# A change to a kernel

A Trainium2 kernel in raw Bass. Each change is traced through the code before it is run; then its result is given, and at the end why.

## The inputs

From the reference program:

~~~python
kernel_name = 'mk_cond_resid_d4_seqx_r8_6dbbe5'
~~~

The reference program's inputs, by name, type and shape:

~~~text
x: float32 [32, 32, 256]
cond_2048: float32 [32, 256]
L0_cond_coupling: float32 [256, 256]
L0_cond_bias: float32 [256]
L1_cond_W_ih: float32 [256, 768]
L1_cond_W_hh: float32 [256, 768]
L1_cond_b_ih: float32 [768]
L1_cond_b_hh: float32 [768]
L3_cond_rms_weight: float32 [256]
L3_cond_Wk: float32 [256, 256]
L3_cond_Wo: float32 [256, 256]
L3_cond_ln_gamma: float32 [256]
L3_cond_ln_beta: float32 [256]
~~~

## The kernel

This version passes the check below.

~~~python
from contextlib import ExitStack
import numpy as np
import concourse.bass as bass
from concourse import mybir
F32 = mybir.dt.float32
BF16 = mybir.dt.bfloat16
F16 = mybir.dt.float16
I32 = mybir.dt.int32
ALU = mybir.AluOpType
ACT = mybir.ActivationFunctionType
AX_X = mybir.AxisListType.X
P = 128
B, T, N = 32, 32, 256
R = N // P
J = 4
W = R * B
TILES = B // 4
FIRST = 3
HALFWAY = 14
PEEL = 3
NBLK = 8
EPS = 1e-6
DT, EPSN, ALPHA, BETA, CLAMP = 0.01, 0.08, 0.7, 0.8, 20.0
C = 0.5 * DT
SHIFT = ALPHA / BETA
def stage_coefficients():
    e = np.eye(5)
    p, q1, q2, q3, q4 = e
    a = EPSN * C
    p2 = p + a * (q1 - BETA * p)
    p3 = p + a * (q2 - BETA * p2)
    p4 = p + 2 * a * (q3 - BETA * p3)
    pn = p + a / 3 * ((q1 - BETA * p) + 2 * (q2 - BETA * p2) + 2 * (q3 - BETA * p3) + (q4 - BETA * p4))
    l3 = q1 - C * p2
    l4 = (q1 - 2 * C * p3) / 2
    lf = (-q1 + q2 + 2 * q3 + q4) / 3 - C / 3 * p4
    return l3, l4, lf, pn
L3C, L4C, LFC, PNC = (tuple(float(v) for v in x) for x in stage_coefficients())
PU = 2 * PNC[4]
K_ID, K_FEAT, K_IND, K_BD, K_HALF, K_END = 0, 128, 130, 162, 178, 182
def constants():
    k = np.zeros((P, K_END), np.float32)
    k[:, K_ID:K_ID + P] = np.eye(P)
    p = np.arange(P)
    for r in range(R):
        k[:, K_FEAT + r] = -(P * r + p)
    k[p, K_IND + (p // T) * NBLK + (p % T) // (T // NBLK)] = 1
    k[p, K_BD + p // NBLK] = 1
    k[:, K_HALF:K_HALF + 4] = -0.5
    bsel = np.zeros((P, P), np.float32)
    for part in range(3):
        for j in range(J):
            for s in range(2):
                bsel[32 * part + 2 * j + s, 32 * j:32 * j + 32] = 1
    return k, bsel
def build(nc, x, cond, cond_t, coup_t, l0_bias, w_ih, w_hh, gate_b, rms_w, wk_t, wo_t, gamma, beta, konst, kbsel, out):
    with ExitStack() as ctx:
        def sb(name, shape, dt=F32):
            return ctx.enter_context(nc.sbuf_tensor(name, shape, dt))
        def ps(name, shape, dt=F32):
            return ctx.enter_context(nc.psum_tensor(name, shape, dt))
        def sem(name):
            return ctx.enter_context(nc.semaphore(name))
        kon = sb("kon", [P, K_END])
        bselw = sb("bselw", [P, P])
        bselb = sb("bselb", [P, P], BF16)
        coup = sb("coup", [P, R, N])
        condT = sb("condT", [P, W])
        x3 = sb("x3", [P, TILES, N])
        xT = sb("xT", [P, T, W])
        drv = sb("drv", [P, T, W])
        drv3 = sb("drv3", [P, T, W])
        lb = sb("lb", [P, R])
        dbias = sb("dbias", [P, 2, R])
        q1raw = sb("q1raw", [P, W])
        q1 = sb("q1", [P, W])
        q2 = sb("q2", [P, W])
        q3 = sb("q3", [P, W])
        q4h = sb("q4h", [P, W])
        pu = sb("pu", [P, W])
        pn = sb("pn", [P, 2, W])
        psum_acc = sb("pacc", [P, 3, W])
        t_full = sb("t_full", [P, W])
        sq = sb("sq", [P, W])
        g3 = sb("g3", [P, W])
        base = sb("base", [P, W])
        gp = sb("gp", [P, 3, W])
        gpf = sb("gpf", [P, W])
        z = sb("z", [P, 3, W])
        zf = sb("zf", [P, W])
        lin3 = sb("lin3", [P, W])
        lin4 = sb("lin4", [P, 2, W])
        linf = sb("linf", [P, 3, W])
        q1f = sb("q1f", [P, W])
        wih = sb("wih", [P, R, J, 192])
        whh = sb("whh", [P, R, J, 192])
        bsrc = sb("bsrc", [8, N])
        bres = sb("bres", [8, N])
        bprt = sb("bprt", [8, N], BF16)
        bmov = sb("bmov", [P, N], BF16)
        x1 = sb("x1", [P, 2, W])
        hT = sb("hT", [P, W])
        hB = sb("hB", [P, W])
        rz = sb("rz", [P, 2, 64])
        zg = sb("zg", [P, 64])
        zc = sb("zc", [P, 64])
        rn = sb("rn", [P, 64])
        pre = sb("pre", [P, 64])
        ng = sb("ng", [P, 64])
        un = sb("un", [P, 64])
        zh = sb("zh", [P, 64])
        x2 = sb("x2", [P, R, B, T])
        gridn = sb("gridn", [P, 64])
        gridx = sb("gridx", [P, 64])
        ixb = sb("ixb", [P, B * N])
        dist = sb("dist", [P, R, N])
        hat = sb("hat", [P, B * R * N])
        wkT = sb("wkT", [P, 2, N])
        woT = sb("woT", [P, 2, N])
        rmsb = sb("rmsb", [P, N])
        qvb = sb("qvb", [P, N])
        qk = sb("qk", [P, N])
        gam = sb("gam", [P, N])
        bet = sb("bet", [P, N])
        x3b = drv[:, :, :].rearrange("p t w -> p (t w)").rearrange("p (g n) -> p g n", g=TILES)
        blk = sb("blk", [P, 2, N])
        blkT = sb("blkT", [P, 2, 2, P])
        junk = sb("junk", [P, 2, 2, N])
        ss = sb("ss", [P, 2])
        ms = sb("ms", [P, 2])
        sc = sb("sc", [P, 2])
        rs = sb("rs", [P, 2])
        score = sb("score", [P, 2, 32])
        soft = sb("soft", [P, 2, 4, 32])
        mx = sb("mx", [P, 2, 3, 4])
        attc = sb("attc", [P, 2, 32])
        attw = sb("attw", [P, 2, 4 * P])
        val = sb("val", [P, 2, N])
        st6 = sb("st6", [P, TILES, 6])
        mv = sb("mv", [P, TILES, 2])
        rstd = sb("rstd", [P, TILES])
        vare = sb("vare", [P, TILES])
        nmean = sb("nmean", [P, TILES])
        nbias = sb("nbias", [P, TILES])
        nrm = xT[:, :, :].rearrange("p t w -> p (t w)").rearrange("p (g n) -> p g n", g=TILES)
        yout = drv3[:, :, :].rearrange("p t w -> p (t w)").rearrange("p (g n) -> p g n", g=TILES)
        p_l0 = ps("p_l0", [P, 512])
        p_gru = [ps(f"p_gru{i}", [P, 512]) for i in range(2)]
        p_x = ps("p_x", [P, 512])
        p_x3 = ps("p_x3", [P, 4, 2, N])
        scratch = nc.dram_tensor("grid_scratch", [B, N], F32, kind="Internal").ap()
        ident = kon[:, K_ID:K_ID + P]
        ld_coup, ld_cond, ld_kon = sem("ld_coup"), sem("ld_cond"), sem("ld_kon")
        ld_grid, ld_ih, ld_hh, ld_bias, ld_att, ld_kb = sem("ld_grid"), sem("ld_ih"), sem("ld_hh"), sem("ld_bias"), sem("ld_att"), sem("ld_kb")
        ld_first, ld_x, ld_ix = sem("ld_first"), sem("ld_x"), sem("ld_ix")
        zeroed, grid_step, grid_ready, grid_out = sem("zeroed"), sem("grid_step"), sem("grid_ready"), sem("grid_out")
        dbias_ready, drv_ready = sem("dbias_ready"), sem("drv_ready")
        part_ready, rest_ready, bias_ready, bias_act, qk_ready = sem("part_ready"), sem("rest_ready"), sem("bias_ready"), sem("bias_act"), sem("qk_ready")
        q_ready, q_kept, clipped, t_ready = sem("q_ready"), sem("q_kept"), sem("clipped"), sem("t_ready")
        sq_ready, g3_ready, base_ready, coupled = sem("sq_ready"), sem("g3_ready"), sem("base_ready"), sem("coupled")
        lin_done, p_ready = sem("lin_done"), sem("p_ready")
        sp2_ready, sp3_ready, sp4_ready, spf_ready = sem("sp2_ready"), sem("sp3_ready"), sem("sp4_ready"), sem("spf_ready")
        z2_ready, z3_ready, z4_ready, zf_ready, q1f_ready, lfa_ready = (
            sem("z2_ready"), sem("z3_ready"), sem("z4_ready"), sem("zf_ready"), sem("q1f_ready"), sem("lfa_ready"))
        x1_ready, x2_ready, x2_last, zh_ready = sem("x1_ready"), sem("x2_ready"), sem("x2_last"), sem("zh_ready")
        gate_psum, rz_ready, zg_ready, zc_ready, n_ready = sem("gate_psum"), sem("rz_ready"), sem("zg_ready"), sem("zc_ready"), sem("n_ready")
        rn_ready, pre_ready, un_ready, hB_ready, hT_ready = (
            sem("rn_ready"), sem("pre_ready"), sem("un_ready"), sem("hB_ready"), sem("hT_ready"))
        dist_ready, hat_ready = sem("dist_ready"), sem("hat_ready")
        x3_psum, x3_act, x3_dve, x3b_ready = sem("x3_psum"), sem("x3_act"), sem("x3_dve"), sem("x3b_ready")
        blk_psum, blk_ready, blkT_psum, blkT_ready = sem("blk_psum"), sem("blk_ready"), sem("blkT_psum"), sem("blkT_ready")
        key_psum, val_psum, val_ready, ss_ready, sc_ready, ms_ready, rs_ready, score_ready = (
            sem("key_psum"), sem("val_psum"), sem("val_ready"), sem("ss_ready"), sem("sc_ready"), sem("ms_ready"),
            sem("rs_ready"), sem("score_ready"))
        soft_step, exp_ready, attw_ready, y_psum = sem("soft_step"), sem("exp_ready"), sem("attw_ready"), sem("y_psum")
        stat_done, mv_ready, var_ready, rstd_ready, nbias_ready, nrm_act, nrm_dve, gam_pool, y_pool, y_dve, stored = (
            sem("stat_done"), sem("mv_ready"), sem("var_ready"), sem("rstd_ready"), sem("nbias_ready"), sem("nrm_act"), sem("nrm_dve"),
            sem("gam_pool"), sem("y_pool"), sem("y_dve"), sem("stored"))
        LIN = ["pa", "l3", "pb", "l4a", "lfb", "l4b", "pc", "lfc", "pd"]
        def lin_count(t, name):
            return len(LIN) * t + LIN.index(name) + 1
        q_of = {1: q1, 2: q2, 3: q3, 4: q4h}
        q_psum = p_x[:, 0:W]
        CUBIC = {1: -C / 3, 2: -C / 3, 3: -C / 3, 4: -2 * C / 9}
        SELF = {1: 1.0, 2: 0.0, 3: 0.0, 4: 2 * LFC[4]}
        SOFT = 7
        block = ctx.enter_context(nc.Block())
        @block.sync
        def _(sp):
            sp.dma_start(coup[:, :, :], coup_t).then_inc(ld_coup, 16)
            sp.dma_start(lb[:, :], l0_bias).then_inc(ld_cond, 16)
            sp.dma_start(xT[:, 0:FIRST, :], x[:, 0:FIRST, :]).then_inc(ld_first, 16)
            sp.dma_start(xT[:, FIRST:T, :], x[:, FIRST:T, :]).then_inc(ld_x, 16)
            sp.dma_start(bsrc[:, :], gate_b).then_inc(ld_bias, 16)
            sp.dma_start(bselw[:, :], kbsel).then_inc(ld_kb, 16)
            sp.dma_start(wih[:, :, :, :], w_ih).then_inc(ld_ih, 16)
            sp.dma_start(whh[:, :, :, :], w_hh).then_inc(ld_hh, 16)
            sp.wait_ge(grid_ready, 1)
            sp.dma_start(scratch.rearrange("b (q f) -> (b q) f", f=64), gridx[:, :]).then_inc(grid_out, 16)
            sp.wait_ge(grid_out, 16)
            flat = scratch.rearrange("b n -> (b n)")
            for h in range(4):
                seg = B * N // 4
                sp.dma_start(ixb[:, seg * h:seg * (h + 1)],
                             flat[seg * h:seg * (h + 1)].partition_broadcast(P)).then_inc(ld_ix, 16)
            sp.dma_start(wkT[:, :, :], wk_t).then_inc(ld_att, 16)
            sp.dma_start(woT[:, :, :], wo_t).then_inc(ld_att, 16)
            sp.dma_start(rmsb[:, :], rms_w.partition_broadcast(P)).then_inc(ld_att, 16)
            sp.dma_start(gam[:, :], gamma.partition_broadcast(P)).then_inc(ld_att, 16)
            sp.dma_start(bet[:, :], beta.partition_broadcast(P)).then_inc(ld_att, 16)
            sp.dma_start(qvb[:, :], cond[1, :].partition_broadcast(P)).then_inc(ld_att, 16)
            for g in (0, 1, 4, 5):
                if g < 2:
                    sp.wait_ge(y_pool, g + 1)
                else:
                    sp.wait_ge(y_dve, g + 1)
                sp.dma_start(out[4 * g:4 * g + 4, :, :].rearrange("b t n -> (b t) n"), yout[:, g, :]).then_inc(stored, 16)
            sp.wait_ge(stored, 16 * TILES)
        @block.scalar
        def _(act):
            act.dma_start(condT[:, :], cond_t).then_inc(ld_cond, 16)
            act.dma_start(kon[:, :], konst).then_inc(ld_kon, 16)
            act.dma_start(gridn[:, :], cond.rearrange("b (q f) -> (b q) f", f=64)).then_inc(ld_grid, 16)
            def scale_p(t, which):
                act.wait_ge(p_ready, t + 1)
                if which == "f":
                    nc.scalar.mul(gpf[:, :], pu[:, :], -PU * LFC[0]).then_inc(spf_ready, 1)
                elif which == 2:
                    nc.scalar.mul(gp[:, 0, :], pu[:, :], PU * C).then_inc(sp2_ready, 1)
                else:
                    nc.scalar.mul(gp[:, 1, :], pu[:, :], -PU * L3C[0]).then_inc(sp3_ready, 1)
                    nc.scalar.mul(gp[:, 2, :], pu[:, :], -PU * L4C[0]).then_inc(sp4_ready, 1)
            def hat_dist(b, r):
                nc.scalar.activation(dist[:, r, :], ixb[:, bass.ds(b * N, N)], ACT.Abs,
                                     bias=kon[:, K_FEAT + r:K_FEAT + r + 1]).then_inc(dist_ready, 1)
            def hat_weight(b, r):
                act.wait_ge(dist_ready, b * R + (r + 1))
                nc.scalar.activation(hat[:, bass.ds(b * R * N + r * N, N)], dist[:, r, :], ACT.Relu,
                                     bias=1.0, scale=-1.0).then_inc(hat_ready, 1)
            def bias_part(n):
                if n == 0:
                    act.wait_ge(zeroed, 2)
                    act.wait_ge(ld_bias, 16)
                    nc.scalar.copy(bmov[0:8, :], bsrc[:, :]).then_inc(part_ready, 1)
                else:
                    act.wait_ge(rest_ready, 1)
                    nc.scalar.copy(bprt[:, :], bres[:, :]).then_inc(part_ready, 1)
                    nc.scalar.copy(bmov[32:40, :], bres[:, :]).then_inc(bias_act, 1)
            def gate_rz(u):
                act.wait_ge(gate_psum, u + 1)
                nc.scalar.activation(rz[:, :, :].rearrange("p g f -> p (g f)"), p_gru[u_parity[0]][:, 64:192],
                                     ACT.Tanh, scale=0.5).then_inc(rz_ready, 1)
                act.wait_ge(rz_ready, u + 1)
                if u + 2 < T:
                    scale_p(u + 2, "f")
                nc.scalar.activation(zg[:, :], rz[:, 1, :], ACT.Copy, bias=0.5, scale=0.5).then_inc(zg_ready, 1)
                nc.scalar.activation(zc[:, :], rz[:, 1, :], ACT.Copy, bias=-0.5, scale=0.5).then_inc(zc_ready, 1)
            def gate_n(u):
                act.wait_ge(pre_ready, u + 1)
                nc.scalar.activation(ng[:, :], pre[:, :], ACT.Tanh).then_inc(n_ready, 1)
            u_parity = [0]
            def step(t, network, gates, hats):
                u_parity[0] = t % 2
                for s in range(1, 5):
                    if network:
                        src = q1raw[:, :] if s == 1 else q_psum
                        scale = 2.0 if s == 4 else 1.0
                        act.wait_ge(q_ready, t * 4 + s)
                        if s > 1:
                            nc.scalar.activation(sq[:, :], src, ACT.Square, scale=scale).then_inc(sq_ready, 1)
                        nc.scalar.activation(t_full[:, :], src, ACT.Tanh, scale=scale).then_inc(t_ready, 1)
                        if s == 1:
                            act.wait_ge(clipped, t + 1)
                            nc.scalar.activation(sq[:, :], q1[:, :], ACT.Square, scale=scale).then_inc(sq_ready, 1)
                    if s == 1:
                        if gates:
                            gate_rz(t - 2)
                        elif network:
                            scale_p(t, "f")
                    if t == 0 and s == 1:
                        bias_part(0)
                    if t == 0 and s == 3:
                        bias_part(1)
                    if s == 4 and t == 0:
                        act.wait_ge(ld_kb, 16)
                        nc.scalar.copy(bselb[:, :], bselw[:, :]).then_inc(bias_act, 1)
                    if s == 2:
                        if gates:
                            gate_n(t - 2)
                        if hats:
                            if t == PEEL:
                                act.wait_ge(ld_ix, 16 * 4)
                            hat_dist(t - PEEL, 0)
                    if s == 3:
                        if hats:
                            hat_weight(t - PEEL, 0)
                            hat_dist(t - PEEL, 1)
                    if s == 4:
                        if hats:
                            hat_weight(t - PEEL, 1)
                        if network and t != T - 1:
                            scale_p(t + 1, 2)
                            scale_p(t + 1, 34)
            scale_p(0, 2)
            scale_p(0, 34)
            for t in range(PEEL):
                step(t, True, t >= 2, False)
            for t in range(PEEL, T):
                step(t, True, True, True)
            def hat_batch(b):
                act.wait_ge(hat_ready, b * R)
                hat_dist(b, 0)
                hat_dist(b, 1)
                hat_weight(b, 0)
                hat_weight(b, 1)
            step(T, False, True, False)
            hat_batch(T - 3)
            act.wait_ge(hat_ready, (T - 2) * R)
            hat_dist(T - 2, 0)
            step(T + 1, False, True, False)
            hat_dist(T - 2, 1)
            hat_weight(T - 2, 0)
            hat_weight(T - 2, 1)
            hat_batch(T - 1)
            def sampled(g):
                act.wait_ge(x3_psum, g + 1)
                nc.scalar.copy(x3[:, g, :], p_x3[:, g % 4, g // 4, :]).then_inc(x3_act, 1)
            def keys(h):
                act.wait_ge(blkT_psum, h + 1)
                nc.scalar.copy(blkT[:, h, :, :].rearrange("p c n -> p (c n)"), p_l0[:, h * N:h * N + N]).then_inc(blkT_ready, 1)
            def squares(h):
                act.wait_ge(key_psum, h + 1)
                nc.scalar.activation(junk[:, h, 0, :], p_gru[h][:, 0:N], ACT.Square, scale=N ** -0.5,
                                     accum_out=ss[:, h:h + 1]).then_inc(ss_ready, 1)
                act.wait_ge(val_psum, h + 1)
                nc.scalar.copy(val[:, h, :], p_gru[1 - h][:, N:2 * N]).then_inc(val_ready, 1)
            def exps(h):
                act.wait_ge(soft_step, SOFT * h + 3)
                nc.scalar.activation(soft[:, h, 2, :], soft[:, h, 1, :], ACT.Exp).then_inc(exp_ready, 1)
            def norms(m):
                act.wait_ge(nbias_ready, m // 2 + 1)
                for g in (2 * m, 2 * m + 1):
                    nc.scalar.activation(nrm[:, g, :], p_x3[:, g % 4, g // 4, :], ACT.Identity, bias=nbias[:, g:g + 1],
                                         scale=rstd[:, g:g + 1]).then_inc(nrm_act, 1)
            def block_sums(h):
                act.wait_ge(blk_psum, h + 1)
                nc.scalar.copy(blk[:, h, :], p_x[:, 0:N]).then_inc(blk_ready, 1)
            sampled(0)
            sampled(2)
            sampled(4)
            block_sums(0)
            keys(0)
            squares(0)
            sampled(6)
            block_sums(1)
            exps(0)
            keys(1)
            squares(1)
            exps(1)
            norms(0)
            norms(2)
            for n, g in enumerate((2, 3, 6, 7)):
                act.wait_ge(y_dve, n + 1)
                act.dma_start(out[4 * g:4 * g + 4, :, :].rearrange("b t n -> (b t) n"), yout[:, g, :]).then_inc(stored, 16)
        @block.tensor
        def _(pe):
            def couple():
                for rm in range(R):
                    for rnn in range(R):
                        for j in range(J):
                            ins = nc.tensor.matmul(p_l0[32 * j:32 * j + 32, 32 * rnn:32 * rnn + 32],
                                                   coup[:, rm, P * rnn + 32 * j:P * rnn + 32 * j + 32], t_full[:, 32 * rm:32 * rm + 32],
                                                   start=rnn == 0 and rm == 0, stop=rm == R - 1, skip_group_check=True)
                return ins
            def gate_bias(par):
                nc.tensor.matmul(p_gru[par][:, 0:N], bselb[:, :], bmov[:, :], start=True, stop=False, skip_group_check=True)
            def gate_x(par, r):
                for j in range(J):
                    nc.tensor.matmul(p_gru[par][32 * j:32 * j + 32, 0:192], x1[:, par, 32 * r:32 * r + 32],
                                     wih[:, r, j, :], start=False, stop=False, skip_group_check=True)
            def gate_h(par, r):
                for j in range(J):
                    ins = nc.tensor.matmul(p_gru[par][32 * j:32 * j + 32, 64:256], hT[:, 32 * r:32 * r + 32],
                                           whh[:, r, j, :], start=False, stop=(r == R - 1),
                                           skip_group_check=True)
                if r == R - 1:
                    ins.then_inc(gate_psum, 1)
            def keep_warm(bank, count):
                for _ in range(count):
                    nc.tensor.matmul(bank, bselb[:, :], bmov[:, :], start=True, stop=True, skip_group_check=True)
            def step(t, network, products, par):
                for s in range(1, 5):
                    if network:
                        pe.wait_ge(t_ready, t * 4 + s)
                        if s > 1:
                            pe.wait_ge(q_kept, t * 3 + (s - 1))
                        couple().then_inc(coupled, 1)
                    if products:
                        if s == 1:
                            gate_bias(par)
                            pe.wait_ge(x1_ready, t)
                            gate_x(par, 0)
                        if s == 2:
                            gate_x(par, 1)
                        if s == 3:
                            pe.wait_ge(hT_ready, t)
                            gate_h(par, 0)
                        if s == 4:
                            gate_h(par, 1)
            pe.wait_ge(ld_coup, 16)
            step(0, True, False, 1)
            pe.wait_ge(bias_ready, 1)
            pe.wait_ge(bias_act, 2)
            pe.wait_ge(ld_ih, 16)
            pe.wait_ge(ld_hh, 16)
            step(1, True, True, 0)
            with pe.Fori(2, T, 2) as t:
                step(t, True, True, 1)
                step(t + 1, True, True, 0)
            step(T, False, True, 1)
            pe.wait_ge(ld_att, 16 * 6)
            pe.wait_ge(q_ready, 4 * T + 1)
            def sample(g):
                pe.wait_ge(hat_ready, (4 * g + 4) * R)
                if g >= 4:
                    pe.wait_ge(x3_dve if g % 2 else x3_act, (g - 4) // 2 + 1)
                for r in range(R):
                    for j in range(J):
                        b = 4 * g + j
                        ins = nc.tensor.matmul(p_x3[32 * j:32 * j + 32, g % 4, g // 4, :], x2[:, r, b, :],
                                               hat[:, (b * R + r) * N:(b * R + r + 1) * N],
                                               start=(r == 0 and g < 4), stop=False, skip_group_check=True)
                    for j in range(J):
                        b = 4 * g + j
                        ins = nc.tensor.matmul(p_x3[32 * j:32 * j + 32, g % 4, g // 4, P * r:P * r + P], x2[:, r, b, :], ident,
                                               start=False, stop=(r == R - 1), skip_group_check=True)
                ins.then_inc(x3_psum, 1)
            def block_sums(h):
                if h == 1:
                    pe.wait_ge(blk_ready, 1)
                for g in range(4 * h, 4 * h + 4):
                    pe.wait_ge(x3_dve if g % 2 else x3_act, g // 2 + 1)
                    j = g % 4
                    ins = nc.tensor.matmul(p_x[32 * j:32 * j + 32, 0:N], kon[:, K_IND:K_IND + 32],
                                           x3[:, g, :], start=True, stop=True, skip_group_check=True)
                ins.then_inc(blk_psum, 1)
            def turn(h):
                pe.wait_ge(blk_ready, h + 1)
                for c in range(2):
                    c0 = (h * 2 + c) * P
                    ins = nc.tensor.transpose(p_l0[:, c0:c0 + P], blk[:, h, P * c:P * c + P], ident)
                ins.then_inc(blkT_psum, 1)
            def keys(h):
                pe.wait_ge(blkT_ready, h + 1)
                if h == 1:
                    pe.wait_ge(val_ready, 1)
                for c in range(2):
                    ins = nc.tensor.matmul(p_gru[h][:, 0:N], blkT[:, h, c, :], wkT[:, c, :], start=(c == 0), stop=(c == 1),
                                           skip_group_check=True)
                ins.then_inc(key_psum, 1)
            def values(h):
                if h == 1:
                    pe.wait_ge(sc_ready, 1)
                for c in range(2):
                    ins = nc.tensor.matmul(p_gru[1 - h][:, N:2 * N], blkT[:, h, c, :], woT[:, c, :], start=(c == 0), stop=(c == 1),
                                           skip_group_check=True)
                ins.then_inc(val_psum, 1)
            def attend(h):
                pe.wait_ge(val_ready, h + 1)
                for g in range(4):
                    if g % 2 == 0:
                        pe.wait_ge(attw_ready, 2 * h + g // 2 + 1)
                    if h == 1:
                        pe.wait_ge(nrm_act if g < 2 else nrm_dve, g % 2 + 1)
                    nc.tensor.matmul(p_x3[:, g, h, :], attw[:, h, P * g:P * g + P], val[:, h, :], start=False, stop=True,
                                     skip_group_check=True).then_inc(y_psum, 1)
            keep_warm(p_x3[:, 3, 0, :], 5)
            pe.wait_ge(ld_kon, 16)
            pe.wait_ge(x2_ready, T - 1)
            pe.wait_ge(x2_last, 1)
            for g in range(5):
                sample(g)
            block_sums(0)
            sample(5)
            turn(0)
            sample(6)
            keys(0)
            values(0)
            sample(7)
            block_sums(1)
            turn(1)
            keep_warm(p_x[:, 0:N], 4)
            keys(1)
            attend(0)
            values(1)
            keep_warm(p_l0[:, 0:N], 12)
            attend(1)
        @block.gpsimd
        def _(pool):
            nc.gpsimd.memset(bmov[:, :], 0.0).then_inc(zeroed, 1)
            nc.gpsimd.memset(score[:, :, :], 0.0).then_inc(zeroed, 1)
            pool.wait_ge(ld_grid, 16)
            nc.gpsimd.tensor_scalar(gridn[:, :], gridn[:, :], 1.0, 0.5 * (N - 1), ALU.add, ALU.mult).then_inc(grid_step, 1)
            pool.wait_ge(grid_step, 1)
            nc.gpsimd.tensor_scalar(gridx[:, :], gridn[:, :], 0.0, float(N - 1), ALU.max, ALU.min).then_inc(grid_ready, 1)
            pool.wait_ge(ld_cond, 32)
            nc.gpsimd.tensor_scalar(pu[:, :], condT[:, :], -SHIFT, 1.0 / PU, ALU.add, ALU.mult).then_inc(p_ready, 1)
            for n, c in enumerate((C, C / 3)):
                ins = nc.gpsimd.tensor_scalar(dbias[:, n, :], lb[:, :], -SHIFT, c, ALU.add, ALU.mult)
            ins.then_inc(dbias_ready, 1)
            pool.wait_ge(dbias_ready, 1)
            pool.wait_ge(ld_first, 16)
            driven = [0]
            def drive(first, last, third):
                c, dst = ((C, drv), (C / 3, drv3))[third]
                for r in range(R):
                    ins = nc.gpsimd.tensor_scalar(dst[:, first:last, 32 * r:32 * r + 32], xT[:, first:last, 32 * r:32 * r + 32],
                                                  c, dbias[:, third, r:r + 1], ALU.mult, ALU.add)
                ins.then_inc(drv_ready, 1)
                driven[0] += 1
                pool.wait_ge(drv_ready, driven[0])
            def bias_rest(source, part, out_ap, signal):
                pool.wait_ge(part_ready, part)
                nc.gpsimd.tensor_tensor(out_ap, source, (bmov[0:8, :], bprt[:, :])[part - 1], ALU.subtract).then_inc(signal, 1)
            def z2(t):
                pool.wait_ge(sp2_ready, t + 1)
                nc.gpsimd.tensor_tensor(z[:, 0:1, :], drv[:, bass.ds(t, 1), :], gp[:, 0:1, :], ALU.subtract).then_inc(z2_ready, 1)
            def step(t, network, inputs, gates):
                if network:
                    pool.wait_ge(sp3_ready, t + 1)
                    nc.gpsimd.tensor_tensor(z[:, 1, :], drv[:, t, :], gp[:, 1, :], ALU.subtract).then_inc(z3_ready, 1)
                pool.wait_ge(clipped, t + 1)
                if inputs:
                    if not network:
                        pool.wait_ge(x2_ready, t - 2)
                    nc.gpsimd.tensor_tensor(x1[:, (t - 1) % 2, :], xT[:, t - 1, :], q1[:, :], ALU.add).then_inc(x1_ready, 1)
                if network:
                    pool.wait_ge(sp4_ready, t + 1)
                    nc.gpsimd.tensor_tensor(z[:, 2, :], drv[:, t, :], gp[:, 2, :], ALU.subtract).then_inc(z4_ready, 1)
                    nc.gpsimd.tensor_scalar(q1f[:, :], q1[:, :], LFC[1], 0.0, ALU.mult, ALU.add).then_inc(q1f_ready, 1)
                    if t == 0:
                        drive(0, FIRST, 1)
                    pool.wait_ge(spf_ready, t + 1)
                    nc.gpsimd.tensor_tensor(zf[:, :], drv3[:, t, :], gpf[:, :], ALU.subtract).then_inc(zf_ready, 1)
                    pool.wait_ge(q1f_ready, t + 1)
                    pool.wait_ge(zf_ready, t + 1)
                    nc.gpsimd.tensor_tensor(linf[:, 0, :], zf[:, :], q1f[:, :], ALU.add).then_inc(lfa_ready, 1)
                if t == 0:
                    bias_rest(bsrc[:, :], 1, bres[:, :], rest_ready)
                    pool.wait_ge(rest_ready, 1)
                    bias_rest(bres[:, :], 2, bmov[64:72, :], bias_ready)
                    pool.wait_ge(bias_ready, 1)
                if gates:
                    keep(t)
                if t == 1:
                    pool.wait_ge(ld_x, 16)
                    drive(FIRST, T, 0)
                elif t in (2, 3):
                    drive((FIRST, HALFWAY)[t - 2], (HALFWAY, T)[t - 2], 1)
                if gates:
                    mix(t)
                if network:
                    pool.wait_ge(lin_done, lin_count(t, "pd"))
                    nc.gpsimd.tensor_scalar(pu[:, :], pn[:, 1, :], (-CLAMP - SHIFT) / PU, (CLAMP - SHIFT) / PU,
                                            ALU.max, ALU.min).then_inc(p_ready, 1)
                    if t != T - 1:
                        z2(t + 1)
            def keep(t):
                pool.wait_ge(zg_ready, t - 1)
                pool.wait_ge(hB_ready, t - 1)
                nc.gpsimd.tensor_tensor(zh[:, :], zg[:, :], hB[:, :], ALU.mult).then_inc(zh_ready, 1)
                if t < T:
                    pool.wait_ge(zc_ready, t - 1)
                    pool.wait_ge(n_ready, t - 1)
                    nc.gpsimd.tensor_tensor(un[:, :], zc[:, :], ng[:, :], ALU.mult).then_inc(un_ready, 1)
            def mix(t):
                pool.wait_ge(hT_ready, t)
                nc.gpsimd.tensor_tensor(x2[:, :, :, bass.ds(t - 2, 1)],
                                        x1[:, t % 2, :].rearrange("p (r b o) -> p r b o", r=R, o=1),
                                        hT[:, :].rearrange("p (r b o) -> p r b o", r=R, o=1), ALU.add).then_inc(x2_ready, 1)
            drive(0, FIRST, 0)
            z2(0)
            for t in range(T + 1):
                step(t, t < T, t >= 1, t >= 2)
            keep(T + 1)
            pool.wait_ge(ld_att, 16 * 6)
            nc.gpsimd.tensor_tensor(qk[:, :], rmsb[:, :], qvb[:, :], ALU.mult).then_inc(qk_ready, 1)
            def shifted(g):
                pool.wait_ge(x3_dve if g % 2 else x3_act, g // 2 + 1)
                nc.gpsimd.tensor_tensor(x3b[:, g, :], x3[:, g, :], bet[:, :], ALU.add).then_inc(x3b_ready, 1)
            def key_rms(h):
                pool.wait_ge(ms_ready, h + 1)
                nc.gpsimd.tensor_tensor(rs[:, h:h + 1], ms[:, h:h + 1], kon[:, K_HALF:K_HALF + 1], ALU.pow).then_inc(rs_ready, 1)
            def deviation(m):
                two = slice(2 * m, 2 * m + 2)
                pool.wait_ge(var_ready, m + 1)
                nc.gpsimd.tensor_tensor(rstd[:, two], vare[:, two], kon[:, K_HALF:K_HALF + 2], ALU.pow).then_inc(rstd_ready, 1)
                if m % 2 == 0:
                    pool.wait_ge(rstd_ready, m + 1)
                    nc.gpsimd.tensor_tensor(nbias[:, two], nmean[:, two], rstd[:, two], ALU.mult).then_inc(nbias_ready, 1)
            def times_gamma(m):
                for g in (2 * m, 2 * m + 1):
                    pool.wait_ge(nrm_act, m + g % 2 + 1)
                    nc.gpsimd.tensor_tensor(nrm[:, g, :], nrm[:, g, :], gam[:, :], ALU.mult).then_inc(gam_pool, 1)
            def plus_shifted(m):
                for g in (2 * m, 2 * m + 1):
                    pool.wait_ge(gam_pool, g + 1)
                    nc.gpsimd.tensor_tensor(yout[:, g, :], nrm[:, g, :], x3b[:, g, :], ALU.add).then_inc(y_pool, 1)
            for g in range(4):
                shifted(g)
            key_rms(0)
            for g in range(4, 8):
                shifted(g)
            key_rms(1)
            deviation(0)
            times_gamma(0)
            deviation(1)
            plus_shifted(0)
            deviation(2)
            deviation(3)
            times_gamma(2)
        @block.vector
        def _(dve):
            dve.wait_ge(ld_cond, 32)
            nc.vector.tensor_copy(q1raw[:, :], condT[:, :]).then_inc(q_ready, 1)
            nc.vector.tensor_copy(q1[:, :], condT[:, :]).then_inc(clipped, 1)
            nc.vector.tensor_copy(hT[:, :], condT[:, :]).then_inc(hT_ready, 1)
            nc.vector.transpose(hB[:, :], condT[:, :]).then_inc(hB_ready, 1)
            def linear(out_ap, in0, scalar, in1):
                nc.vector.scalar_tensor_tensor(out=out_ap, in0=in0, scalar=scalar, in1=in1, op0=ALU.mult,
                                               op1=ALU.add).then_inc(lin_done, 1)
            def cubic(t, s):
                dve.wait_ge(sq_ready, t * 4 + s)
                nc.vector.scalar_tensor_tensor(out=g3[:, :], in0=sq[:, :], scalar=-3.0 + SELF[s] / CUBIC[s], in1=q_of[s][:, :], op0=ALU.add,
                                               op1=ALU.mult).then_inc(g3_ready, 1)
            def base_sum(t, s):
                lin = {1: z[:, 0, :], 2: lin3[:, :], 3: lin4[:, 1, :], 4: linf[:, 2, :]}[s]
                dve.wait_ge(g3_ready, t * 4 + s)
                nc.vector.scalar_tensor_tensor(out=base[:, :], in0=g3[:, :], scalar=CUBIC[s], in1=lin, op0=ALU.mult,
                                               op1=ALU.add).then_inc(base_ready, 1)
            def next_q(t, s):
                dve.wait_ge(base_ready, t * 4 + s)
                dve.wait_ge(coupled, t * 4 + s)
                u = C if s < 4 else C / 3
                dsts = (q1raw[:, :],) if s == 4 else (q_psum, q_of[s + 1][:, :])
                for dst, signal in zip(dsts, (q_ready, q_kept)):
                    nc.vector.scalar_tensor_tensor(out=dst, in0=p_l0[:, 0:W], scalar=u, in1=base[:, :], op0=ALU.mult,
                                                   op1=ALU.add).then_inc(signal, 1)
            def clip(t):
                dve.wait_ge(q_ready, t * 4 + 1)
                nc.vector.tensor_scalar(q1[:, :], q1raw[:, :], -CLAMP, CLAMP, ALU.max, ALU.min).then_inc(clipped, 1)
            def cell_rn(u, par):
                dve.wait_ge(rz_ready, u + 1)
                nc.vector.scalar_tensor_tensor(out=rn[:, :], in0=rz[:, 0, :], scalar=1.0, in1=p_gru[par][:, 192:256],
                                               op0=ALU.add, op1=ALU.mult).then_inc(rn_ready, 1)
            def cell_pre(u, par):
                dve.wait_ge(rn_ready, u + 1)
                nc.vector.scalar_tensor_tensor(out=pre[:, :], in0=rn[:, :], scalar=0.5, in1=p_gru[par][:, 0:64],
                                               op0=ALU.mult, op1=ALU.add).then_inc(pre_ready, 1)
            def cell_un(u):
                dve.wait_ge(n_ready, u + 1)
                nc.vector.scalar_tensor_tensor(out=un[:, :], in0=zg[:, :], scalar=-1.0, in1=ng[:, :], op0=ALU.add,
                                               op1=ALU.mult).then_inc(un_ready, 1)
            def cell_h(u):
                dve.wait_ge(un_ready, u + 1)
                nc.vector.tensor_tensor(hB[:, :], zh[:, :], un[:, :], ALU.subtract).then_inc(hB_ready, 1)
            def cell_t(u):
                dve.wait_ge(hB_ready, u + 2)
                nc.vector.transpose(hT[:, :], hB[:, :]).then_inc(hT_ready, 1)
            def step(t, gates):
                par = t % 2
                if t:
                    clip(t)
                dve.wait_ge(clipped, t + 1)
                dve.wait_ge(p_ready, t + 1)
                linear(psum_acc[:, 0, :], pu[:, :], PU * PNC[0] / PNC[1], q1[:, :])
                cubic(t, 1)
                dve.wait_ge(z3_ready, t + 1)
                linear(lin3[:, :], q1[:, :], L3C[1], z[:, 1, :])
                base_sum(t, 1)
                if gates:
                    cell_rn(t - 2, par)
                next_q(t, 1)
                if gates:
                    cell_pre(t - 2, par)
                dve.wait_ge(q_kept, t * 3 + 1)
                linear(psum_acc[:, 1, :], psum_acc[:, 0, :], PNC[1] / PNC[2], q2[:, :])
                cubic(t, 2)
                dve.wait_ge(z4_ready, t + 1)
                linear(lin4[:, 0, :], q1[:, :], L4C[1], z[:, 2, :])
                base_sum(t, 2)
                dve.wait_ge(lfa_ready, t + 1)
                linear(linf[:, 1, :], q2[:, :], LFC[2], linf[:, 0, :])
                next_q(t, 2)
                if gates:
                    cell_h(t - 2)
                dve.wait_ge(q_kept, t * 3 + 2)
                linear(lin4[:, 1, :], q2[:, :], L4C[2], lin4[:, 0, :])
                cubic(t, 3)
                if gates:
                    cell_t(t - 2)
                base_sum(t, 3)
                linear(psum_acc[:, 2, :], psum_acc[:, 1, :], PNC[2] / PNC[3], q3[:, :])
                next_q(t, 3)
                linear(linf[:, 2, :], q3[:, :], LFC[3], linf[:, 1, :])
                dve.wait_ge(q_kept, t * 3 + 3)
                linear(pn[:, 1, :], psum_acc[:, 2, :], PNC[3] / PU, q4h[:, :])
                cubic(t, 4)
                base_sum(t, 4)
                next_q(t, 4)
            for t in range(T):
                step(t, t >= 2)
            clip(T)
            for k in (T, T + 1):
                cell_rn(k - 2, k % 2)
                cell_pre(k - 2, k % 2)
                cell_un(k - 2)
                dve.wait_ge(zh_ready, k - 1)
                cell_h(k - 2)
                cell_t(k - 2)
            dve.wait_ge(x1_ready, T)
            dve.wait_ge(hT_ready, T + 1)
            nc.vector.tensor_tensor(x2[:, :, :, T - 1:T], x1[:, (T + 1) % 2, :].rearrange("p (r b o) -> p r b o", r=R, o=1),
                                    hT[:, :].rearrange("p (r b o) -> p r b o", r=R, o=1), ALU.add).then_inc(x2_last, 1)
            def sampled(g):
                dve.wait_ge(x3_psum, g + 1)
                nc.vector.tensor_copy(x3[:, g, :], p_x3[:, g % 4, g // 4, :]).then_inc(x3_dve, 1)
            def scores(h):
                dve.wait_ge(ss_ready, h + 1)
                nc.vector.tensor_scalar(ms[:, h:h + 1], ss[:, h:h + 1], EPS, None, ALU.add).then_inc(ms_ready, 1)
                dve.wait_ge(qk_ready, 1)
                nc.vector.tensor_tensor_reduce(out=junk[:, h, 1, :], in0=p_gru[h][:, 0:N], in1=qk[:, :], scale=1.0, scalar=0.0,
                                               op0=ALU.mult, op1=ALU.add, accum_out=sc[:, h:h + 1]).then_inc(sc_ready, 1)
            def scores_end(h):
                dve.wait_ge(zeroed, 2)
                dve.wait_ge(sc_ready, h + 1)
                dve.wait_ge(rs_ready, h + 1)
                nc.vector.tensor_tensor(score[:, h, 0:1], sc[:, h:h + 1], rs[:, h:h + 1], ALU.mult).then_inc(score_ready, 1)
            def four(ap):
                return ap.rearrange("p (b n) -> p b n", n=NBLK)
            def spread(ap):
                return ap.rearrange("p (b o) -> p b o", o=1).broadcast_to([P, 4, NBLK])
            def softmax_max(h):
                base_step = SOFT * h
                dve.wait_ge(score_ready, h + 1)
                nc.vector.transpose(soft[:, h, 0, :], score[:, h, :]).then_inc(soft_step, 1)
                dve.wait_ge(soft_step, base_step + 1)
                nc.vector.tensor_reduce(mx[:, h, 0, :], four(soft[:, h, 0, :]), AX_X, ALU.max).then_inc(soft_step, 1)
                dve.wait_ge(soft_step, base_step + 2)
                nc.vector.tensor_tensor(four(soft[:, h, 1, :]), four(soft[:, h, 0, :]), spread(mx[:, h, 0, :]),
                                        ALU.subtract).then_inc(soft_step, 1)
            def softmax_sum(h):
                base_step = SOFT * h
                dve.wait_ge(exp_ready, h + 1)
                nc.vector.tensor_reduce(mx[:, h, 1, :], four(soft[:, h, 2, :]), AX_X, ALU.add).then_inc(soft_step, 1)
                dve.wait_ge(soft_step, base_step + 4)
                nc.vector.reciprocal(mx[:, h, 2, :], mx[:, h, 1, :]).then_inc(soft_step, 1)
                dve.wait_ge(soft_step, base_step + 5)
                nc.vector.tensor_tensor(four(soft[:, h, 3, :]), four(soft[:, h, 2, :]), spread(mx[:, h, 2, :]),
                                        ALU.mult).then_inc(soft_step, 1)
                dve.wait_ge(soft_step, base_step + 6)
                nc.vector.transpose(attc[:, h, :], soft[:, h, 3, :]).then_inc(soft_step, 1)
                dve.wait_ge(soft_step, base_step + 7)
                for two in range(2):
                    member = kon[:, K_BD + 8 * two:K_BD + 8 * two + 8].rearrange("p (b o) -> p b o", o=1).broadcast_to([P, 8, T])
                    nc.vector.tensor_scalar(attw[:, h, 2 * P * two:2 * P * two + 2 * P].rearrange("p (b t) -> p b t", t=T), member,
                                            attc[:, h, 0:1], None, ALU.mult).then_inc(attw_ready, 1)
            def stats(g):
                dve.wait_ge(y_psum, g + 1)
                nc.vector.bn_stats(st6[:, g, :], p_x3[:, g % 4, g // 4, :]).then_inc(stat_done, 1)
            def moments(m):
                dve.wait_ge(stat_done, 2 * m + 2)
                for g in (2 * m, 2 * m + 1):
                    ins = nc.vector.bn_aggr(mv[:, g, :], st6[:, g, :])
                ins.then_inc(mv_ready, 1)
            def shift(m):
                two = slice(2 * m, 2 * m + 2)
                dve.wait_ge(mv_ready, m + 1)
                if m % 2 == 0:
                    nc.vector.tensor_scalar(nmean[:, two], mv[:, two, 0], -1.0, None, ALU.mult)
                nc.vector.tensor_scalar(vare[:, two], mv[:, two, 1], EPS, None, ALU.add).then_inc(var_ready, 1)
            def centre(m):
                for g in (2 * m, 2 * m + 1):
                    nc.vector.scalar_tensor_tensor(out=nrm[:, g, :], in0=p_x3[:, g % 4, g // 4, :], scalar=mv[:, g, 0:1], in1=gam[:, :],
                                                   op0=ALU.subtract, op1=ALU.mult).then_inc(nrm_dve, 1)
            def finish(g):
                dve.wait_ge(rstd_ready, g // 2 + 1)
                dve.wait_ge(x3b_ready, g + 1)
                dve.wait_ge(nrm_dve, g // 4 * 2 + g % 2 + 1)
                nc.vector.scalar_tensor_tensor(out=yout[:, g, :], in0=nrm[:, g, :], scalar=rstd[:, g:g + 1],
                                               in1=x3b[:, g, :], op0=ALU.mult, op1=ALU.add).then_inc(y_dve, 1)
            def plus_shifted(m):
                for g in (2 * m, 2 * m + 1):
                    dve.wait_ge(x3b_ready, g + 1)
                    dve.wait_ge(gam_pool, g - 1)
                    nc.vector.tensor_tensor(yout[:, g, :], nrm[:, g, :], x3b[:, g, :], ALU.add).then_inc(y_dve, 1)
            sampled(1)
            sampled(3)
            sampled(5)
            scores(0)
            scores_end(0)
            sampled(7)
            softmax_max(0)
            softmax_sum(0)
            scores(1)
            stats(0)
            stats(1)
            scores_end(1)
            softmax_max(1)
            moments(0)
            shift(0)
            stats(2)
            softmax_sum(1)
            stats(3)
            moments(1)
            shift(1)
            centre(1)
            stats(4)
            stats(5)
            stats(6)
            moments(2)
            stats(7)
            shift(2)
            finish(2)
            moments(3)
            finish(3)
            shift(3)
            centre(3)
            finish(6)
            finish(7)
            plus_shifted(2)
def rows_on_partitions(w):
    return w.reshape(R, P, -1).transpose(1, 0, 2)
def gate_weights(w, gates):
    blocks = w.reshape(R, P, 3, R, J, 32)[:, :, gates]
    return blocks.transpose(1, 0, 4, 2, 3, 5).reshape(P, R, J, 192)
def gate_biases(b_ih, b_hh):
    bi = b_ih.reshape(3, R, J, 32).transpose(2, 0, 1, 3)
    bh = b_hh.reshape(3, R, J, 32).transpose(2, 0, 1, 3)
    rows = np.zeros((J, 2, 4, R, 32), np.float32)
    rows[:, 0, 0] = bi[:, 2]
    rows[:, 0, 1:3] = bi[:, 0:2]
    rows[:, 1, 1:4] = bh
    return rows.reshape(8, N)
def laid_out(i):
    konst, bsel = constants()
    return [
        ("x", i["x"].reshape(B, T, R, P).transpose(3, 1, 2, 0).reshape(P, T, W)),
        ("cond", i["cond_2048"]),
        ("cond_t", i["cond_2048"].reshape(B, R, P).transpose(2, 1, 0).reshape(P, W)),
        ("coup_t", rows_on_partitions(i["L0_cond_coupling"].T)),
        ("l0_bias", i["L0_cond_bias"].reshape(R, P).T),
        ("w_ih", gate_weights(i["L1_cond_W_ih"], [2, 0, 1])),
        ("w_hh", gate_weights(i["L1_cond_W_hh"], [0, 1, 2])),
        ("gate_b", gate_biases(i["L1_cond_b_ih"], i["L1_cond_b_hh"])),
        ("rms_w", i["L3_cond_rms_weight"]),
        ("wk_t", rows_on_partitions(i["L3_cond_Wk"].T)),
        ("wo_t", rows_on_partitions(i["L3_cond_Wo"].T)),
        ("gamma", i["L3_cond_ln_gamma"]),
        ("beta", i["L3_cond_ln_beta"]),
        ("const_tables", konst),
        ("const_bias_rows", bsel),
    ]
def kernel(**inputs):
    import concourse.bacc as _bacc
    from concourse.bass_utils import run_bass_kernel_spmd as _run
    nc = _bacc.Bacc("TRN2", target_bir_lowering=False, num_devices=1)
    arrays, args = {}, []
    for name, a in laid_out({n: np.asarray(a) for n, a in inputs.items()}):
        arrays[f"in_{name}_dram"] = a = np.ascontiguousarray(a)
        args.append(nc.dram_tensor(f"in_{name}_dram", a.shape, mybir.dt.from_np(a.dtype), kind="ExternalInput").ap())
    res = nc.dram_tensor("out_0_dram", (B, T, N), F32, kind="ExternalOutput").ap()
    build(nc, *args, res)
    r = _run(nc, [arrays], core_ids=[0])
    return r.results[0]["out_0_dram"]
~~~

## The check

Each version is built for the chip and then run in the instruction-level simulator with its race detector on. The run must end, and the outputs must be finite and agree with the reference within bounds. A version can fail by a data race, a semaphore race, a deadlock, NaN or inf, wrong values, a read of memory that it has not written, or a refusal by the build. The simulator fills memory that was never written with NaN and refuses most reads of bytes that still belong to an earlier tile.

## Change 1, to the kernel above

~~~diff
--- before.py
+++ after.py
@@ -273,6 +273,8 @@
                             act.wait_ge(clipped, t + 1)
                             nc.scalar.activation(sq[:, :], q1[:, :], ACT.Square, scale=scale).then_inc(sq_ready, 1)
                     if s == 1:
+                        if network:
+                            scale_p(t, 34)
                         if gates:
                             gate_rz(t - 2)
                         elif network:
@@ -300,9 +302,7 @@
                             hat_weight(t - PEEL, 1)
                         if network and t != T - 1:
                             scale_p(t + 1, 2)
-                            scale_p(t + 1, 34)
             scale_p(0, 2)
-            scale_p(0, 34)
             for t in range(PEEL):
                 step(t, True, t >= 2, False)
             for t in range(PEEL, T):
@@ -675,12 +675,12 @@
                 dve.wait_ge(p_ready, t + 1)
                 linear(psum_acc[:, 0, :], pu[:, :], PU * PNC[0] / PNC[1], q1[:, :])
                 cubic(t, 1)
-                dve.wait_ge(z3_ready, t + 1)
-                linear(lin3[:, :], q1[:, :], L3C[1], z[:, 1, :])
                 base_sum(t, 1)
                 if gates:
                     cell_rn(t - 2, par)
                 next_q(t, 1)
+                dve.wait_ge(z3_ready, t + 1)
+                linear(lin3[:, :], q1[:, :], L3C[1], z[:, 1, :])
                 if gates:
                     cell_pre(t - 2, par)
                 dve.wait_ge(q_kept, t * 3 + 1)
~~~

### Trace

1. Hunks in order.
 - Scalar `step`, s == 1: adds `scale_p(t, 34)` under `if network`. It reads `pu`, writes `gp[:, 1, :]` and `gp[:, 2, :]`, waits on `p_ready`, and increments `sp3_ready` and `sp4_ready`.
 - Scalar `step`, s == 4, and the prologue: remove `scale_p(t + 1, 34)` and `scale_p(0, 34)`.
 - Vector `step`: moves `dve.wait_ge(z3_ready, t + 1)` and the `lin3` write from before `base_sum(t, 1)` to after `next_q(t, 1)`. Touched: `lin3`, `z[:, 1, :]`, `q1`, `lin_done`.

2. Counts of `scale_p(.., 34)`. Before: once for 0, then t + 1 = 1..31, so 32 calls. After: t = 0..31, so 32 calls. `sp3_ready` and `sp4_ready` still reach t + 1 for step t. The call at T = 32 has `network` False and adds none.

3. Can the moved scaling overwrite `gp[:, 1, :]` while Pool reads it for step t-1? `scale_p` begins with `act.wait_ge(p_ready, t + 1)`, and Pool raises that only at the end of step t-1, after its `z3` and `z4` instructions. `pu` is safe too: Pool rewrites it at the end of step t, after waiting on `sp3_ready` and `sp4_ready` at t + 1.

4. Does the new wait on the Scalar queue close a cycle? Take t = 5. Scalar waits for `p_ready` 6, which Pool raises after `lin_count(4, "pd")` = 45 and after `keep(4)` and `mix(4)`. Those need Scalar's step 4 work (`zg_ready`, `n_ready`, `spf_ready`), issued earlier, and Vector's step 4. Vector's "pd" for step 4 precedes the `next_q(4, 4)` that raises `q_ready` to 21, which Scalar has already waited for. For t = 0, `p_ready` 1 comes from the Pool prologue. `t_ready` for s = 1 is raised before the new wait, so `couple()` proceeds. No cycle appears.

5. `lin_done` order. "l3" still lies between "pa" and "pb", with nine per step, so the only waited count, 9t + 9, is unchanged.

6. `lin3` is now written after `next_q(t, 1)`. Is it finished when `base_sum(t, 2)` reads it? The `g3` instruction of `cubic(t, 2)` follows it on the FIFO Vector queue, and `base_sum` waits for `g3_ready` at 4t + 2. That increment comes from a later Vector instruction, and several instructions lie between write and read. The read is covered.

7. What else did the moved wait protect? `base_sum(t, 1)` now runs before it and reads `lin = {1: z[:, 0, :], ...}`. Pool writes those bytes in `z2(t)`, whose increment is `z2_ready`. No engine's code contains a wait on `z2_ready`; it is only incremented. Formerly `dve.wait_ge(z3_ready, t + 1)` came first, and Pool issues `z3(t)` after `z2(t)` for the same partitions per core, so that wait covered both.

8. Does another wait order the read? Waits before `base_sum(t, 1)`, besides `clip(t)`'s wait for `q_ready` 4t + 1, which Vector raises itself:
 - `clipped` t + 1: raised by Vector itself.
 - `p_ready` t + 1: Pool raises it with the `pu` instruction, before `z2(t)`.
 - `sq_ready` 4t + 1: from Scalar's Square, which follows `clipped` and `q_ready`. Its earlier `scale_p(t, 2)` waits only for `p_ready` t + 1 and feeds `z2`, not the reverse.
 - `g3_ready` 4t + 1: raised by Vector.

 None follows `z2(t)`. The moved `z3_ready` wait comes after the read.

9. First trip, t = 0. Pool does `pu`, two `dbias` instructions, waits for `ld_first` 16, runs `drive(0, FIRST, 0)`, then `z2(0)`. Vector needs only `condT`, `lb`, Scalar's Square and its own `g3`. Neither `ld_first` nor `drv_ready` gates Vector, so `z[:, 0, :]` may still be unwritten at the read. Middle trip, t = 16: `z2(16)` follows `p_ready` 17 and `sp2_ready` 17, unordered with `base_sum(16, 1)`; a stale value from t = 15 is possible. At t = 31 it is the same.

10. The reverse hazard is closed: `z2(t + 1)` follows `lin_count(t, "pd")`, issued after `next_q(t, 1)`, which waited for `base_ready` of that read.

11. Weighing. One fault remains: Pool's write and Vector's read of `z[:, 0, :]` have no ordering in any of the 32 steps. Lack of order holds on every schedule, whereas NaN at t = 0 or stale values depend on timing. The forecast is a reported data race on `z`, with an uninitialised read at step 0 as the secondary possibility.

Verdict before the run: it fails with a data race (chance of passing: 4 in 100).

### Result

The version read memory that it had not written, or went out of bounds.

~~~text
RuntimeError: Attempt to read data for sbuf tensor z (id: 31) accessed memory that's uninitialized
~~~

## Trying a fix

Steps 7 to 9 found this fault. The message's sbuf tensor `z` is read by `base_sum(t, 1)` through `z[:, 0, :]`; uninitialized fits step 0, before `z2(0)`. A direct wait on `z2_ready` at `t + 1` supplies the missing order while `lin3` stays late.

~~~diff
--- before.py
+++ after.py
@@ -676,4 +676,5 @@
                 linear(psum_acc[:, 0, :], pu[:, :], PU * PNC[0] / PNC[1], q1[:, :])
                 cubic(t, 1)
+                dve.wait_ge(z2_ready, t + 1)
                 base_sum(t, 1)
                 if gates:
~~~

`z2(t)` brings `z2_ready` to `t + 1`, so every read now follows its write. The next increment follows "pd" of step t, which Vector issues after this wait, so the count cannot race. No cycle arises: `z2(t)` needs `drv` and the `sp2_ready` of the Scalar prologue or of Scalar step t - 1. The remaining risk is a second ordering fault hidden by the early stop, around the late `lin3` or the moved scaling; their waits appear sufficient. Chance of passing: 93 in 100.

The patched version passed the check.

The pass confirms that one wait restores the order for the read of `z[:, 0, :]` and that the later `lin3` write and the moved scaling hold under this check; the patched version was not run on a chip. The patch cures the fault and keeps all of the change. It gives up the unsafe overlap of that read with `z2(t)`. The same wait just before `cubic(t, 1)` would also order it, but would hold `g3` too.

## Why change 1 failed

A read on one engine of what another engine wrote needs a wait on that write or on something ordered after it. The Trainium skill's architecture page says engines run in parallel and order only through semaphores. Before the change, the `z3_ready` wait stood ahead of the read, and Pool issues `z3(t)` after `z2(t)` over the same partitions. A chip could read leftover or stale values (not run).

The trace in hindsight. The missing order was found in steps 7 to 9; the kind of failure that step 11 forecast first was not the one reported. It says "Lack of order holds on every schedule, whereas NaN at t = 0 or stale values depend on timing" and ranks the uninitialised read second. That left the timing at t = 0 open, though step 9 had already listed the unequal chains. Step 9's "Vector needs only `condT`, `lb`, Scalar's Square and its own `g3`" leaves out the `p_ready` wait that step 8 lists; Pool raises that count before `z2(0)`, so the conclusion stands.

Pool has five instructions from `dbias` through `z2(0)`, plus the `ld_first` wait, after the `p_ready` increment. Vector has two, "pa" and `g3`, before the read, and its `g3` waits for Scalar's Square, which has just the `scale_p(0, 2)` multiply and one Tanh ahead of it on that queue once the loads are issued. From the multiply through `g3` that is four instructions in turn against Pool's five and a load, so a read before any write of `z[:, 0, :]` was the likelier order, though counts alone do not settle it. The stated check refuses such a read.

The stale values that step 9 named for later steps were not reached by the failing run; the patched version closes them with the same wait on `z2_ready`. The counts in steps 2, 4 and 5 hold on recount.

To carry over. When a wait is moved later past another access, list every earlier access, on the signalling engine or ordered before its signal, that the wait also covered, and check that another wait still orders each conflicting pair. For the first trip, count what each side still has to do, since a buffer not yet written can be met as an uninitialised read.
